# A change to a kernel

A Trainium2 kernel in raw Bass. Each change is traced through the code before it is run; then its result is given, and at the end why.

## The reference

~~~python
import numpy as np
import jax
import jax.numpy as jnp
def _softmax(x, axis=-1):
    return jax.nn.softmax(x, axis=axis)
def _gelu(x):
    return jax.nn.gelu(x, approximate=True)
def _silu(x):
    return jax.nn.silu(x)
def _sigmoid(x):
    return jax.nn.sigmoid(x)
def _layernorm(x, axis=-1, eps=1e-05):
    m = jnp.mean(x, axis=axis, keepdims=True)
    v = jnp.var(x, axis=axis, keepdims=True)
    return (x - m) / jnp.sqrt(v + eps)
def _scatter_add(tgt, idx, src, axis=0):
    return tgt.at[idx].add(src)
def _segment_sum(src, seg, n):
    return jax.ops.segment_sum(src, seg, n)
kernel_name = 'mk_sandwich_d1_jaxref_r4_2ba063'
def setup_inputs(seed: int=0):
    np.random.seed(seed)
    _w = jnp.asarray
    def _L0_attn_setup():
        import jax, jax.numpy as jnp
        import numpy as np
        N_HEAD = 16
        PAGE_SIZE = 64
        ROPE_THETA = 10000.0
        def _rope_tables(T, D, dtype):
            inv = 1.0 / ROPE_THETA ** (np.arange(0, D, 2, dtype=np.float32) / D)
            ang = np.outer(np.arange(T, dtype=np.float32), inv)
            return (jnp.asarray(np.cos(ang), dtype), jnp.asarray(np.sin(ang), dtype))
        def _apply_rope(x, cos, sin):
            x1 = x[..., 0::2]
            x2 = x[..., 1::2]
            c = cos[None, :, None, :]
            s = sin[None, :, None, :]
            out = jnp.stack([x1 * c - x2 * s, x1 * s + x2 * c], axis=-1)
            return out.reshape(x.shape)
        key = jax.random.key(seed)
        ks = jax.random.split(key, 6)
        B, T, E = (2, 512, 256)
        L = E // 2
        sc = lambda fan: 1.0 / np.sqrt(fan)
        return {'x': jax.random.normal(ks[0], (B, T, E), jnp.float32), 'wq': jax.random.normal(ks[1], (E, E), jnp.float32) * sc(E), 'w_down': jax.random.normal(ks[2], (E, L), jnp.float32) * sc(E), 'wk_up': jax.random.normal(ks[3], (L, E), jnp.float32) * sc(L), 'wv_up': jax.random.normal(ks[4], (L, E), jnp.float32) * sc(L), 'wo': jax.random.normal(ks[5], (E, E), jnp.float32) * sc(E)}
    _L0_attn_in = _L0_attn_setup()
    def _L0_ffn_setup():
        import jax, jax.numpy as jnp
        import numpy as np
        D_IN, D_HID = (256, 1024)
        def _ternary(key, shape):
            return jax.random.randint(key, shape, -1, 2).astype(jnp.float32)
        def _tlin(x, w, s):
            return jnp.einsum('bsi,oi->bso', x, w) * s
        key = jax.random.key(seed)
        ks = jax.random.split(key, 12)
        inv = lambda fan: 1.0 / np.sqrt(fan).astype(np.float32)
        return {'x': jax.random.normal(ks[0], (4, 512, D_IN), dtype=jnp.float32), 'w1_w': _ternary(ks[1], (D_HID, D_IN)), 'w1_s': jax.random.uniform(ks[2], (D_HID,), dtype=jnp.float32) * inv(D_IN), 'w2_w': _ternary(ks[3], (D_HID, D_IN)), 'w2_s': jax.random.uniform(ks[4], (D_HID,), dtype=jnp.float32) * inv(D_IN), 'h1_w': _ternary(ks[5], (D_HID, D_HID)), 'h1_s': jax.random.uniform(ks[6], (D_HID,), dtype=jnp.float32) * inv(D_HID), 'h2_w': _ternary(ks[7], (D_HID, D_HID)), 'h2_s': jax.random.uniform(ks[8], (D_HID,), dtype=jnp.float32) * inv(D_HID), 'w3_w': _ternary(ks[9], (D_IN, D_HID)), 'w3_s': jax.random.uniform(ks[10], (D_IN,), dtype=jnp.float32) * inv(D_HID)}
    _L0_ffn_in = _L0_ffn_setup()
    _d = {'L0_attn_x': _L0_attn_in['x'], 'L0_attn_wq': _L0_attn_in['wq'], 'L0_attn_w_down': _L0_attn_in['w_down'], 'L0_attn_wk_up': _L0_attn_in['wk_up'], 'L0_attn_wv_up': _L0_attn_in['wv_up'], 'L0_attn_wo': _L0_attn_in['wo'], 'L0_ffn_w1_w': _L0_ffn_in['w1_w'], 'L0_ffn_w1_s': _L0_ffn_in['w1_s'], 'L0_ffn_w2_w': _L0_ffn_in['w2_w'], 'L0_ffn_w2_s': _L0_ffn_in['w2_s'], 'L0_ffn_h1_w': _L0_ffn_in['h1_w'], 'L0_ffn_h1_s': _L0_ffn_in['h1_s'], 'L0_ffn_h2_w': _L0_ffn_in['h2_w'], 'L0_ffn_h2_s': _L0_ffn_in['h2_s'], 'L0_ffn_w3_w': _L0_ffn_in['w3_w'], 'L0_ffn_w3_s': _L0_ffn_in['w3_s']}
    _x0 = _d['L0_attn_x']
    _d['L0_attn_x'] = jax.random.normal(jax.random.fold_in(jax.random.key(seed), 1), (16, 512, 256), dtype=_x0.dtype)
    del _x0
    return _d
def reference(L0_attn_x, L0_attn_wq, L0_attn_w_down, L0_attn_wk_up, L0_attn_wv_up, L0_attn_wo, L0_ffn_w1_w, L0_ffn_w1_s, L0_ffn_w2_w, L0_ffn_w2_s, L0_ffn_h1_w, L0_ffn_h1_s, L0_ffn_h2_w, L0_ffn_h2_s, L0_ffn_w3_w, L0_ffn_w3_s):
    def _L0_attn_ref(x, wq, w_down, wk_up, wv_up, wo):
        import jax, jax.numpy as jnp
        import numpy as np
        N_HEAD = 16
        PAGE_SIZE = 64
        ROPE_THETA = 10000.0
        def _rope_tables(T, D, dtype):
            inv = 1.0 / ROPE_THETA ** (np.arange(0, D, 2, dtype=np.float32) / D)
            ang = np.outer(np.arange(T, dtype=np.float32), inv)
            return (jnp.asarray(np.cos(ang), dtype), jnp.asarray(np.sin(ang), dtype))
        def _apply_rope(x, cos, sin):
            x1 = x[..., 0::2]
            x2 = x[..., 1::2]
            c = cos[None, :, None, :]
            s = sin[None, :, None, :]
            out = jnp.stack([x1 * c - x2 * s, x1 * s + x2 * c], axis=-1)
            return out.reshape(x.shape)
        B, T, E = x.shape
        H = N_HEAD
        D = E // H
        q = (x @ wq).reshape(B, T, H, D)
        lat = x @ w_down
        k = (lat @ wk_up).reshape(B, T, H, D)
        v = (lat @ wv_up).reshape(B, T, H, D)
        cos, sin = _rope_tables(T, D, x.dtype)
        q = _apply_rope(q, cos, sin)
        k = _apply_rope(k, cos, sin)
        scale = 1.0 / jnp.sqrt(jnp.asarray(D, x.dtype))
        scores = jnp.einsum('bqhd,bkhd->bhqk', q, k) * scale
        pages = jnp.arange(T) // PAGE_SIZE
        allowed = pages[None, :] <= pages[:, None]
        scores = jnp.where(allowed[None, None], scores, jnp.finfo(scores.dtype).min)
        attn = jax.nn.softmax(scores, axis=-1)
        out = jnp.einsum('bhqk,bkhd->bqhd', attn, v).reshape(B, T, E)
        return out @ wo
    def _L0_ffn_ref(x, w1_w, w1_s, w2_w, w2_s, h1_w, h1_s, h2_w, h2_s, w3_w, w3_s):
        import jax, jax.numpy as jnp
        import numpy as np
        D_IN, D_HID = (256, 1024)
        def _ternary(key, shape):
            return jax.random.randint(key, shape, -1, 2).astype(jnp.float32)
        def _tlin(x, w, s):
            return jnp.einsum('bsi,oi->bso', x, w) * s
        h = jax.nn.silu(_tlin(x, w1_w, w1_s)) * _tlin(x, w2_w, w2_s)
        h = jax.nn.gelu(_tlin(h, h1_w, h1_s), approximate=False)
        h = jax.nn.gelu(_tlin(h, h2_w, h2_s), approximate=False)
        return _tlin(h, w3_w, w3_s)
    x = L0_attn_x
    x = x + _layernorm(_L0_attn_ref(_layernorm(x, axis=-1), L0_attn_wq, L0_attn_w_down, L0_attn_wk_up, L0_attn_wv_up, L0_attn_wo), axis=-1)
    x = x + _layernorm(_L0_ffn_ref(_layernorm(x, axis=-1), L0_ffn_w1_w, L0_ffn_w1_s, L0_ffn_w2_w, L0_ffn_w2_s, L0_ffn_h1_w, L0_ffn_h1_s, L0_ffn_h2_w, L0_ffn_h2_s, L0_ffn_w3_w, L0_ffn_w3_s), axis=-1)
    return x
_drawn_inputs = setup_inputs
def setup_inputs(seed=0):
    import zlib
    import numpy as np
    out = dict(_drawn_inputs(seed))
    spreads = {}
    factors = {}
    for name, (base, spread) in spreads.items():
        noise = np.random.default_rng([zlib.crc32(name.encode()), seed]).standard_normal(out[name].shape)
        drawn = base * np.exp(spread * noise) if base else spread * noise
        out[name] = jnp.asarray(drawn.astype(out[name].dtype))
    for name, factor in factors.items():
        out[name] = (out[name] * factor).astype(out[name].dtype)
    return out
~~~

## The kernel

This version passes the check below. Parts that the changes do not touch are left out, as marked.

~~~python
from contextlib import ExitStack
import numpy as np
import concourse.bass as bass
from concourse import mybir
F32 = mybir.dt.float32
BF16 = mybir.dt.bfloat16
F16 = mybir.dt.float16
I32 = mybir.dt.int32
ALU = mybir.AluOpType
ACT = mybir.ActivationFunctionType
AX = mybir.AxisListType
P = 128
B, T, E = 16, 512, 256
L = E // 2
H, D = 16, 16
F = 1024
PAGE = 64
TT = T // P
KE = E // P
KF = F // P
HG = 4
NG = H // HG
VW = D + 1
COL = 32
LOW = 2048.0
S_IN, S_HID = 1.0 / 16, 1.0 / 32
OUT_SCALE = 0.125
SLOTS = 3
EPS = 1e-5
SCALE = float(D) ** -0.5
# ... lines 31 to 40 left out
def program(nc, x, wq, wd, wk, wv, wo, w1, s1, w2, s2, h1, sh1, h2, sh2, w3, s3,
# ... lines 42 to 44 left out
    with ExitStack() as ctx:
        def sb(name, shape, dt=F32):
            return ctx.enter_context(nc.sbuf_tensor(name, shape, dt))
        def sem(name):
            return ctx.enter_context(nc.semaphore(name))
        w1_sb, w2_sb = sb("w1_sb", [P, KE, F]), sb("w2_sb", [P, KE, F])
        h1_sb, h2_sb = sb("h1_sb", [P, KF, F]), sb("h2_sb", [P, KF, F])
        w3_sb = sb("w3_sb", [P, KF, E])
        wq_sb, wo_sb = sb("wq_sb", [P, KE, E]), sb("wo_sb", [P, KE, E])
        wd_sb = sb("wd_sb", [P, KE, L])
        wk_sb, wv_sb = sb("wk_sb", [P, E]), sb("wv_sb", [P, E])
        cos_sb, sin_sb = sb("cos_sb", [P, T]), sb("sin_sb", [P, T])
# ... lines 57 to 63 stand in the diff
        parts = sb("parts", [P, 2, 3, T], BF16)
        mx, mr = sb("mx", [P, TT, H]), sb("mr", [P, TT, H])
        ms = sb("ms", [P, TT, 8, H], BF16)
        rsum = sb("rsum", [P, TT, HG])
        on = sb("on", [P, TT, E])
        x1n, x1o = sb("x1n", [P, TT, E]), sb("x1o", [P, TT, E])
# ... lines 70 to 75 left out
        hid_a, hid_b = sb("hid_a", [P, KF, T]), sb("hid_b", [P, KF, T])
        probs = hid_b[:, :, :].rearrange("p (s h) t -> p s h t", s=2)
        tmp = sb("tmp", [P, 2, T])
        xt = hid_a[:, 0:TT * E // T, :].rearrange("p a (b e) -> p (a b) e", e=E)
        og = rot[:, 1, 1, :]
        mt = parts[0:3 * H, 0, 0, :]
        xnT = rot[:, 0, :, :]
        latT = rot[:, 1, 0, :]
# ... lines 84 to 88 left out
        def f16(tile):
            n = tile.shape[1]
            two = tile.bitcast(F16)
            return two[:, 0:n], two[:, n:2 * n]
        st = [sb(f"st{n}", [P, TT, 6]) for n in range(4)]
        mv = [sb(f"mv{n}", [P, 3, TT]) for n in range(4)]
        rs = [sb(f"rs{n}", [P, TT]) for n in range(4)]
        ps = ctx.enter_context(nc.psum_tensor("ps", [P, 8, T], F32))
        ps_mt = ps[:, 4, :].bitcast(BF16)[:, 0:T]
        weights_in, wffn_in, const_in, pool_const = (sem(n) for n in
                                                     ("weights_in", "wffn_in", "const_in", "pool_const"))
# ... lines 100 to 107 stand in the diff
            sem(n) for n in ("x_in", "xr_in", "stack_in", "mrow_in", "out_done"))
        stats = [sem(f"stats{n}") for n in range(4)]
        rstd = [sem(f"rstd{n}") for n in range(4)]
        xn_ready, x1_kept, x1_part, x1_ready, xn2_ready, y_done, out_ready = (
# ... lines 112 to 119 stand in the diff
            sem(n) for n in ("st_ps", "exp_done", "av_done", "o_sb", "o_ps", "r_done", "on_done"))
        onT_ps, onT_sb, wo_ps, x2T_ps, x2T_sb = (
            sem(n) for n in ("onT_ps", "onT_sb", "wo_ps", "x2T_ps", "x2T_sb"))
        l1_ps, silu_done, g1_done, l2_ps, g2_done, l3_ps, g3_done, w3_ps, w3_used = (
            sem(n) for n in ("l1_ps", "silu_done", "g1_done", "l2_ps", "g2_done", "l3_ps", "g3_done",
                             "w3_ps", "w3_used"))
        def schedule(eng, steps, branch=False, before_general=None):
            def rest(fast):
                steps(1, 0, 2, fast)
                with eng.Fori(2, B - 1) as i:
                    steps(i, i - 1, i + 1, fast)
                steps(B - 1, B - 2, None, fast)
                steps(None, B - 1, None, fast)
            steps(None, None, 0, None)
            steps(0, None, 1, None)
            if not branch:
                rest(None)
                return
            eng.wait_ge(flag_ready, 1)
            found = eng.value_load(flag[0:1, 0:1])
            with eng.If(found < 1):
                rest(True)
            with eng.Else():
                if before_general:
                    before_general()
                rest(False)
        def later(b):
            return not (isinstance(b, int) and b == 0)
        block = ctx.enter_context(nc.Block())
        @block.sync
        def _(sp):
# ... lines 151 to 175 left out
            def load_x(b, f):
# ... lines 177 to 180 left out
                sp.dma_start(xt, batch(x, b)).then_inc(x_in, 16)
            def reload_x(b):
                if later(b):
                    sp.wait_ge(x1_kept, b)
                sp.dma_start(x1n[:], batch(x, b)).then_inc(xr_in, 16)
            def stacks(b):
# ... lines 187 to 193 stand in the diff
                        if n == 1 and later(b):
                            sp.wait_ge(av_done, STEPS * b)
                        for half_ in range(2):
                            sp.wait_ge(scratch_in[half_], 32 * b + 8 * (n + 1))
                        rows = scratch[n // 2].rearrange("c a (d h) t -> (c a d) (h t)", h=H)
                        for at, to, k in Q_STACK if n == 1 else K_STACK:
                            dst = (qs, ks)[n // 2][to * D:(to + k) * D].rearrange("p h t -> p (h t)")
# ... lines 201 to 224 left out
            schedule(sp, steps, True, load_float32)
            sp.wait_ge(out_done, 16 * B)
        @block.gpsimd
        def _(pool):
# ... lines 229 to 243 stand in the diff
                if a is not None and not later(a):
                    pool.wait_ge(bad_summed, 1)
                    nc.gpsimd.partition_all_reduce(bad_all[:], bad_row[:], P, bass.bass_isa.ReduceOp.add
# ... lines 247 to 253 stand in the diff
                if f is not None:
# ... lines 255 to 293 stand in the diff
                    if g >= 2:
                        act.wait_ge(av_done, STEPS * b + g - 1)
                    elif later(b):
                        act.wait_ge(av_done, STEPS * b + g - 1)
                    two = slice(2 * (u % 2), 2 * (u % 2) + 2)
                    nc.scalar.activation(probs[:, g % 2, two, 0:n], ps[:, two, 0:n], ACT.Exp,
                                         scale=SCALE).then_inc(exp_done, 1)
            def evac_onT(b):
                act.wait_ge(onT_ps, b + 1)
                nc.scalar.copy(turned[:], ps[:, 4:6, :]).then_inc(onT_sb, 1)
            def evac_x2T(b, f):
                act.wait_ge(x2T_ps, b + 1)
                if f is not None:
                    act.wait_ge(g2_done, 8 * (f + 1))
                nc.scalar.copy(tmp[:], ps[:, 4:6, :]).then_inc(x2T_sb, 1)
            def evac_mT(b):
                act.wait_ge(mT_ps, b + 1)
# ... lines 311 to 316 stand in the diff
                    act.wait_ge(out_done, 16 * b)
                elif m >= 2:
                    act.wait_ge(g1_done, 8 * b + m - 1)
                else:
                    act.wait_ge(x2_done, 1)
                nc.scalar.activation(tmp[:, m % 2, :], ps[:, 2 * (m % 2), :], ACT.Silu,
                                     scale=s_sb[:, 0, m:m + 1]).then_inc(silu_done, 1)
            def gelu(b, m, ready, n, done, used, before):
# ... lines 325 to 329 left out
                nc.scalar.activation(tmp[:, m % 2, :], ps[:, m % 4, :], ACT.Gelu,
                                     scale=s_sb[:, n, m:m + 1]).then_inc(done, 1)
            def steps(a, f, p, fast):
# ... lines 333 to 363 stand in the diff
                for t in range(TT):
                    nc.vector.bn_stats(st[n][:, t, :], tiles(t)).then_inc(stats[n], 1)
                mean, square = st[n][:, :, 1::3], st[n][:, :, 2::3]
                dve.wait_ge(stats[n], LN * b + TT)
                nc.vector.tensor_tensor(mv[n][:, 0, :], mean[:, :, 0], mean[:, :, 1], ALU.add).then_inc(stats[n], 1)
                nc.vector.tensor_tensor(mv[n][:, 1, :], mean[:, :, 0], mean[:, :, 1], ALU.subtract).then_inc(stats[n], 1)
# ... lines 370 to 387 left out
            def heads_out(b):
                for g in range(NG):
# ... lines 390 to 401 left out
                    dve.wait_ge(r_done, NG * b + g + 1)
                    if g == 0 and later(b):
                        dve.wait_ge(x2T_ps, b)
                    nc.vector.tensor_tensor(
                        on[:, :, g * HG * D:(g + 1) * HG * D].rearrange("p t (h d) -> p t h d", d=D),
# ... lines 407 to 453 stand in the diff
                w_sb, _, k, n, m = chunks[c]
                dve.wait_ge(chunk_in[c % SLOTS], 16 * (c // SLOTS + 1))
                w = arriving[:, c % SLOTS, :].rearrange("p (k n) -> p k n", n=n)
                both = w_sb[:, k:k + m, :].bitcast(F16)
                whole, low = both[:, :, 0:n], both[:, :, n:2 * n]
# ... lines 459 to 464 left out
            def check_scales():
# ... lines 466 to 471 left out
                nc.vector.tensor_reduce(bad[:, len(chunks):len(chunks) + 1],
                                        s_sq[:].rearrange("p a k -> p (a k)"), AX.X, ALU.add).then_inc(scales_seen, 1)
                dve.wait_ge(scales_seen, 4)
                dve.wait_ge(converted, 3 * len(chunks))
# ... lines 476 to 491 stand in the diff
                n = P * (t + 1)
                dve.wait_ge(mx_ps, 32 * b + u + 1)
                two = slice(4 + 2 * (u % 2), 6 + 2 * (u % 2))
                nc.vector.tensor_reduce(mx[:, t, 2 * h2:2 * h2 + 2], ps[:, two, 0:n], AX.X,
                                        ALU.max).then_inc(mx_used, 1)
            def split_max(b):
                dve.wait_ge(mx_used, 32 * (b + 1))
                nc.vector.tensor_scalar(ms[:, :, 0, :], mx[:], -1.0, None, ALU.mult).then_inc(msplit, 1)
                dve.wait_ge(msplit, 4 * b + 1)
                nc.vector.scalar_tensor_tensor(out=mr[:], in0=mx[:], scalar=-1.0, in1=ms[:, :, 0, :],
                                               op0=ALU.mult, op1=ALU.subtract).then_inc(msplit, 1)
                dve.wait_ge(msplit, 4 * b + 2)
                nc.vector.tensor_copy(ms[:, :, 1, :], mr[:]).then_inc(msplit, 1)
                dve.wait_ge(msplit, 4 * b + 3)
                nc.vector.tensor_tensor(ms[:, :, 2, :], mr[:], ms[:, :, 1, :], ALU.subtract).then_inc(msplit, 1)
# ... lines 507 to 518 left out
            def steps(a, f, p, fast):
                if f is not None and not later(f):
                    take_x2(f, fast)
                if p is not None:
                    norm_x(p)
                if a is not None:
# ... lines 525 to 550 stand in the diff
            nc.vector.memset(ms[:], 0.0).then_inc(sums_clear, 1)
            dve.wait_ge(sums_clear, 2)
            dve.wait_ge(weights_in, WEIGHT_LOADS * 16)
            dve.wait_ge(wffn_in, 80)
            schedule(dve, steps, True)
        @block.tensor
        def _(pe):
            def transposes(src, bank):
                for k in range(KE):
                    for t in range(TT):
# ... lines 561 to 583 stand in the diff
                    last = nc.tensor.matmul(ps[:, t // 2, (t % 2) * E:(t % 2 + 1) * E], latT[:, t * P:(t + 1) * P],
                                            wv_sb[:], start=True, stop=True)
                last.then_inc(v_ps, 1)
            def scores(b, gk):
                g, k = gk // TT, gk % TT
# ... lines 589 to 598 left out
            def weigh(b, gk):
# ... lines 600 to 608 left out
                last.then_inc(av_done, 1)
            def turn_group(b, g):
                pe.wait_ge(o_sb, NG * b + g + 1)
                if g or later(b):
                    pe.wait_ge(on_done, NG * b + g)
# ... lines 614 to 620 stand in the diff
                if f_before is not None and later(f_before):
                    pe.wait_ge(w3_used, TT * f_before)
                scores(b, 0)
                for gk in range(STEPS):
# ... lines 625 to 641 stand in the diff
            def gated_in(b, fast):
                pe.wait_ge(x2_done, b + 1)
                for m in range(KF):
                    if m >= 2:
                        pe.wait_ge(gated, 8 * b + m - 1)
                    for w, bank in ((w1_sb, 0), (w2_sb, 1)):
# ... lines 648 to 661 stand in the diff
                pe.wait_ge(on_done, NG * (b + 1))
                transposes(on, 4).then_inc(onT_ps, 1)
                pe.wait_ge(onT_sb, b + 1)
                for t in range(TT):
                    for k in range(KE):
                        last = nc.tensor.matmul(ps[:, 6 + t // 2, (t % 2) * E:(t % 2 + 1) * E],
# ... lines 668 to 679 stand in the diff
                        pe.wait_ge(mx_used, 32 * b + u - 1)
                    for h in range(2):
                        head = 2 * h2 + h
                        last = nc.tensor.matmul(ps[:, 4 + 2 * (u % 2) + h, 0:n],
                                                qs[0:ROW_MAX, head, t * P:(t + 1) * P], ks[0:ROW_MAX, head, 0:n],
                                                start=True, stop=True)
                    last.then_inc(mx_ps, 1)
            def turn_max(b):
                pe.wait_ge(msplit, 4 * (b + 1))
                for t in range(TT):
                    last = nc.tensor.transpose(ps_mt[:, t * P:(t + 1) * P], ms[:, t].rearrange("p r h -> p (r h)"),
                                               idb_sb[:])
# ... lines 692 to 731 stand in the diff
def tables():
    inv = 1.0 / 10000.0 ** (np.arange(0, D, 2, dtype=np.float32) / D)
    ang = np.outer(np.arange(T, dtype=np.float32), inv)
    cos, sin = (np.repeat(f(ang).astype(np.float32).T, H, axis=0) for f in (np.cos, np.sin))
    tile, page = np.arange(T) // P, np.arange(T) // PAGE % 2
# ... lines 737 to 748 left out
    cols = np.arange(E).reshape(H, D // 2, 2).transpose(2, 1, 0).reshape(E)
# ... lines 750 to 756 left out
        h2=np.asarray(L0_ffn_h2_w).T, sh2=per_tile(L0_ffn_h2_s), w3=np.asarray(L0_ffn_w3_w).T,
# ... lines 758 to 767 left out
~~~

## The check

Each version is built for the chip and then run in the instruction-level simulator with its race detector on. The run must end, and the outputs must be finite and agree with the reference within bounds. A version can fail by a data race, a semaphore race, a deadlock, NaN or inf, wrong values, a read of memory that it has not written, or a refusal by the build. The simulator fills memory that was never written with NaN and refuses most reads of bytes that still belong to an earlier tile.

## Change 1, to the kernel above

~~~diff
--- before.py
+++ after.py
@@ -57,7 +57,7 @@
         s_sb = sb("s_sb", [P, 4, KF])
         s3_sb = sb("s3_sb", [P, E])
         id_sb, idb_sb = sb("id_sb", [P, P]), sb("idb_sb", [P, P], BF16)
-        half = sb("half", [P, TT])
+        half, zero = sb("half", [P, TT]), sb("zero", [P, 1])
         qs, ks = sb("qs", [P, H, T], BF16), sb("ks", [P, H, T], BF16)
         v_sb = sb("v_sb", [P, TT, H, VW])
         rot = sb("rot", [P, 2, 2, T])
@@ -100,8 +100,10 @@
         chunk_in = [sem(f"chunk_in{n}") for n in range(SLOTS)]
         converted, scales_seen, bad_summed, bad_total, flag_ready, float32_in = (
             sem(n) for n in ("converted", "scales_seen", "bad_summed", "bad_total", "flag_ready", "float32_in"))
-        gated, split1, split2, split3, split_x, x2_done, gelu2_done, gelu3_done = (
-            sem(n) for n in ("gated", "split1", "split2", "split3", "split_x", "x2_done", "gelu2_done", "gelu3_done"))
+        high1, high2, high3, high_x, left1, left2, left3, left_x = (
+            sem(n) for n in ("high1", "high2", "high3", "high_x", "left1", "left2", "left3", "left_x"))
+        gated, x2_done, gelu2_done, gelu3_done = (
+            sem(n) for n in ("gated", "x2_done", "gelu2_done", "gelu3_done"))
         sums_clear, max_out = sem("sums_clear"), sem("max_out")
         scratch_in = [sem(f"scratch_in{n}") for n in range(2)]
         x_in, xr_in, stack_in, mrow_in, out_done = (
@@ -112,8 +114,7 @@
             sem(n) for n in ("xn_ready", "x1_kept", "x1_part", "x1_ready", "xn2_ready", "y_done", "out_ready"))
         xT_ps, lat_ps, qk_ps, v_ps, xT_sb, lat_sb, v_sbs = (
             sem(n) for n in ("xT_ps", "lat_ps", "qk_ps", "v_ps", "xT_sb", "lat_sb", "v_sbs"))
-        terms, rotated, high_done, rest_done, mid_done, parts_ready = (
-            sem(n) for n in ("terms", "rotated", "high_done", "rest_done", "mid_done", "parts_ready"))
+        terms, rotated, part_steps = (sem(n) for n in ("terms", "rotated", "part_steps"))
         mx_ps, mx_used, msplit, mT_ps, mT_sb = (
             sem(n) for n in ("mx_ps", "mx_used", "msplit", "mT_ps", "mT_sb"))
         st_ps, exp_done, av_done, o_sb, o_ps, r_done, on_done = (
@@ -187,7 +188,7 @@
                 for n in range(4):
                     if n == 0 and later(b):
                         sp.wait_ge(stack_in, STACKS * b)
-                    sp.wait_ge(parts_ready, 4 * b + n + 1)
+                    sp.wait_ge(part_steps, 4 * (4 * b + n + 1))
                     sp.dma_start(scratch[n // 2, :, n % 2].rearrange("c p t -> p c t"),
                                  parts[:, n % 2]).then_inc(scratch_in[n % 2], 16)
                     if n % 2:
@@ -229,15 +230,21 @@
             def inverse_deviation(n, b):
                 pool.wait_ge(stats[n], LN * (b + 1))
                 nc.gpsimd.tensor_tensor(rs[n][:], mv[n][:, 2, :], half[:], ALU.pow).then_inc(rstd[n], 1)
-            def split_rest(b, n):
-                s = n % 2
-                pool.wait_ge(high_done, 4 * b + n + 1)
-                nc.gpsimd.tensor_tensor(rot[:, s, 1, :], rot[:, s, 0, :], parts[:, s, 0, :],
-                                        ALU.subtract).then_inc(rest_done, 1)
-                pool.wait_ge(rest_done, 4 * b + n + 1)
-                pool.wait_ge(mid_done, 4 * b + n + 1)
-                nc.gpsimd.tensor_tensor(parts[:, s, 2, :], rot[:, s, 1, :], parts[:, s, 1, :],
-                                        ALU.subtract).then_inc(parts_ready, 1)
+            def split_rotated(b, n):
+                s, at = n % 2, 16 * b + 4 * n
+                left, term = rot[:, s, 0, :], rot[:, s, 1, :]
+                high, mid, low = (parts[:, s, c, :] for c in range(3))
+                nothing = zero[:].to_broadcast([P, T])
+                if n >= 2 or later(b):
+                    pool.wait_ge(scratch_in[s], 32 * b + 16 * (n // 2))
+                pool.wait_ge(rotated, 4 * b + n + 1)
+                nc.gpsimd.tensor_tensor(high, left, nothing, ALU.add).then_inc(part_steps, 1)
+                pool.wait_ge(part_steps, at + 1)
+                nc.gpsimd.tensor_tensor(term, left, high, ALU.subtract).then_inc(part_steps, 1)
+                pool.wait_ge(part_steps, at + 2)
+                nc.gpsimd.tensor_tensor(mid, term, nothing, ALU.add).then_inc(part_steps, 1)
+                pool.wait_ge(part_steps, at + 3)
+                nc.gpsimd.tensor_tensor(low, term, mid, ALU.subtract).then_inc(part_steps, 1)
             def steps(a, f, p, fast):
                 if p is not None:
                     inverse_deviation(0, p)
@@ -247,7 +254,7 @@
                                                    ).then_inc(bad_total, 1)
                 if p is not None:
                     for n in range(4):
-                        split_rest(p, n)
+                        split_rotated(p, n)
                 if a is not None:
                     inverse_deviation(1, a)
                     inverse_deviation(2, a)
@@ -255,39 +262,36 @@
                     inverse_deviation(3, f)
             nc.gpsimd.memset(half[:], -0.5).then_inc(pool_const, 1)
             nc.gpsimd.memset(v_sb[:], 1.0).then_inc(pool_const, 1)
-            pool.wait_ge(pool_const, 1)
+            nc.gpsimd.memset(zero[:], 0.0).then_inc(pool_const, 1)
+            pool.wait_ge(pool_const, 3)
             schedule(pool, steps)
         @block.scalar
         def _(act):
             def evac_xT(b):
                 act.wait_ge(xT_ps, b + 1)
                 if later(b):
-                    act.wait_ge(parts_ready, 4 * b)
+                    act.wait_ge(part_steps, 16 * b)
                 nc.scalar.copy(xnT, ps[:, 6:8, :]).then_inc(xT_sb, 1)
             def evac_lat(b):
                 act.wait_ge(lat_ps, b + 1)
-                nc.scalar.copy(latT, ps[:, 2, :]).then_inc(lat_sb, 1)
+                nc.scalar.copy(latT, ps[:, 6, :]).then_inc(lat_sb, 1)
             def evac_v(b):
                 act.wait_ge(v_ps, b + 1)
                 if not later(b):
-                    act.wait_ge(pool_const, 2)
+                    act.wait_ge(pool_const, 3)
                 nc.scalar.copy(v_sb[:, :, :, 0:D],
                                ps[:, 0:2, :].rearrange("p a (b h d) -> p (a b) h d", b=2, d=D)).then_inc(v_sbs, 1)
-            def split_high(b, n):
-                s = n % 2
-                act.wait_ge(rotated, 4 * b + n + 1)
-                if n >= 2 or later(b):
-                    act.wait_ge(scratch_in[s], 32 * b + 16 * (n // 2))
-                nc.scalar.copy(parts[:, s, 0, :], rot[:, s, 0, :]).then_inc(high_done, 1)
-                act.wait_ge(rest_done, 4 * b + n + 1)
-                nc.scalar.copy(parts[:, s, 1, :], rot[:, s, 1, :]).then_inc(mid_done, 1)
             def keep_x1(b):
                 act.wait_ge(x1_ready, b + 1)
                 if later(b):
                     act.wait_ge(out_ready, b)
                 nc.scalar.copy(x1o[:], x1n[:]).then_inc(x1_kept, 1)
-            def exps(b):
+            def exps(b, p):
                 for u in range(2 * STEPS):
+                    if p is not None and u == 6:
+                        evac_xT(p)
+                    if p is not None and u == 10:
+                        evac_lat(p)
                     g, k = u // 2, u // 2 % TT
                     n = T - P * k
                     act.wait_ge(st_ps, 2 * STEPS * b + u + 1)
@@ -311,6 +315,9 @@
                 if later(b):
                     act.wait_ge(mrow_in, 16 * b)
                 nc.scalar.copy(mt, ps_mt[0:3 * H]).then_inc(mT_sb, 1)
+            def high(b, m, ready, dst, scale, done):
+                act.wait_ge(ready, 8 * b + m + 1)
+                nc.scalar.mul(f16(dst[:, m, :])[0], tmp[:, m % 2, :], scale).then_inc(done, 1)
             def silu(b, m):
                 act.wait_ge(l1_ps, 8 * b + m + 1)
                 if m < 2 and later(b):
@@ -333,31 +340,38 @@
                 if f is not None:
                     keep_x1(f)
                 if a is not None:
-                    exps(a)
-                if p is not None:
+                    exps(a, p)
+                elif p is not None:
                     evac_xT(p)
                     evac_lat(p)
-                    evac_v(p)
-                for m in range(KF):
-                    if f is not None:
-                        silu(f, m)
-                    if p is not None and m % 2 == 1:
-                        split_high(p, m // 2)
+                if f is not None:
+                    silu(f, 0)
+                    for m in range(KF):
+                        if m + 1 < KF:
+                            silu(f, m + 1)
+                        if fast:
+                            high(f, m, gated, hid_a, 1.0, high1)
                 if a is not None:
                     evac_onT(a)
+                if p is not None:
+                    evac_v(p)
                 if f is not None:
                     for m in range(KF):
                         gelu(f, m, l2_ps, 2, gelu2_done, g2_done, (g1_done, 8 * (f + 1)))
+                        if fast:
+                            high(f, m, gelu2_done, hid_b, 1.0, high2)
                 if a is not None:
                     evac_x2T(a, f)
                 if f is not None:
                     for m in range(KF):
                         gelu(f, m, l3_ps, 3, gelu3_done, g3_done,
                              (g2_done, 8 * (f + 1)) if a is None else (x2_done, a + 1))
+                        if fast:
+                            high(f, m, gelu3_done, hid_a, OUT_SCALE, high3)
                 if p is not None:
                     evac_mT(p)
             act.wait_ge(wffn_in, 80)
-            schedule(act, steps)
+            schedule(act, steps, True)
         @block.vector
         def _(dve):
             def mean_variance(n, b, tiles):
@@ -407,47 +421,42 @@
                         heads[:, :, :, 0:D], rsum[:].unsqueeze(3).to_broadcast([P, TT, HG, D]),
                         ALU.mult).then_inc(on_done, 1)
             def rotate(b, n):
-                s, bank = n % 2, 4 + 2 * (n // 2)
+                s, bank = n % 2, (4, 2)[n // 2]
                 dve.wait_ge(qk_ps, 2 * b + n // 2 + 1)
                 if n == 0:
                     dve.wait_ge(v_ps, b + 1)
                 if n >= 2:
-                    dve.wait_ge(parts_ready, 4 * b + n - 1)
+                    dve.wait_ge(part_steps, 4 * (4 * b + n - 1))
                 first, second = ((cos_sb, sin_sb), (sin_sb, cos_sb))[n % 2]
                 nc.vector.tensor_tensor(rot[:, s, 0, :], ps[:, bank, :], first[:], ALU.mult).then_inc(terms, 1)
                 nc.vector.tensor_tensor(rot[:, s, 1, :], ps[:, bank + 1, :], second[:], ALU.mult).then_inc(terms, 1)
                 dve.wait_ge(terms, 8 * b + 2 * n + 2)
                 nc.vector.tensor_tensor(rot[:, s, 0, :], rot[:, s, 0, :], rot[:, s, 1, :],
                                         (ALU.subtract, ALU.add)[n % 2]).then_inc(rotated, 1)
-            def split(src, high, low, scale, steps_done, at, done):
-                nc.vector.tensor_scalar(high, src, scale, None, ALU.mult).then_inc(steps_done, 1)
-                dve.wait_ge(steps_done, at + 1)
+            def low_part(src, high, low, scale, left, at, done):
                 nc.vector.scalar_tensor_tensor(out=src, in0=src, scalar=scale, in1=high, op0=ALU.mult,
-                                               op1=ALU.subtract).then_inc(steps_done, 1)
-                dve.wait_ge(steps_done, at + 2)
+                                               op1=ALU.subtract).then_inc(left, 1)
+                dve.wait_ge(left, at)
                 nc.vector.tensor_scalar(low, src, LOW, None, ALU.mult).then_inc(done, 1)
-            def gate(b, m, fast):
+            def gate(b, m):
                 dve.wait_ge(silu_done, 8 * b + m + 1)
-                dst = tmp[:, m % 2, :]
-                nc.vector.scalar_tensor_tensor(out=dst, in0=ps[:, 2 * (m % 2) + 1, :],
+                nc.vector.scalar_tensor_tensor(out=tmp[:, m % 2, :], in0=ps[:, 2 * (m % 2) + 1, :],
                                                scalar=s_sb[:, 1, m:m + 1], in1=tmp[:, m % 2, :],
                                                op0=ALU.mult, op1=ALU.mult).then_inc(gated, 1)
-                dve.wait_ge(gated, 8 * b + m + 1)
+            def take(b, m, fast, ready, high_done, dst, scale, left, done):
                 if fast:
-                    split(dst, *f16(hid_a[:, m, :]), 1.0, split1, 16 * b + 2 * m, g1_done)
+                    dve.wait_ge(high_done, 8 * b + m + 1)
+                    low_part(tmp[:, m % 2, :], *f16(dst[:, m, :]), scale, left, 8 * b + m + 1, done)
                 else:
-                    nc.vector.tensor_copy(hid_a[:, m, :], dst).then_inc(g1_done, 1)
-            def take(b, m, fast, ready, dst, scale, steps_done, done):
-                dve.wait_ge(ready, 8 * b + m + 1)
-                if fast:
-                    split(tmp[:, m % 2, :], *f16(dst[:, m, :]), scale, steps_done, 16 * b + 2 * m, done)
-                else:
+                    dve.wait_ge(ready, 8 * b + m + 1)
                     nc.vector.tensor_copy(dst[:, m, :], tmp[:, m % 2, :]).then_inc(done, 1)
             def take_x2(b, fast):
                 dve.wait_ge(x2T_sb, b + 1)
                 if fast:
                     both = turned[:].bitcast(F16)
-                    split(tmp[:], both[:, :, 0:T], both[:, :, T:2 * T], 1.0, split_x, 2 * b, x2_done)
+                    nc.vector.tensor_copy(both[:, :, 0:T], tmp[:]).then_inc(high_x, 1)
+                    dve.wait_ge(high_x, b + 1)
+                    low_part(tmp[:], both[:, :, 0:T], both[:, :, T:2 * T], 1.0, left_x, b + 1, x2_done)
                 else:
                     nc.vector.tensor_copy(turned[:], tmp[:]).then_inc(x2_done, 1)
             def convert(c):
@@ -476,16 +485,19 @@
                 nc.vector.tensor_reduce(bad_row[:], bad[:, 0:len(chunks) + 1], AX.X, ALU.add).then_inc(bad_summed, 1)
                 dve.wait_ge(bad_total, 1)
                 nc.vector.tensor_copy(flag[:], bad_all[0:1, :]).then_inc(flag_ready, 1)
-            def attn_norms(b):
+            def proj(t):
+                return ps[:, 6 + t // 2, (t % 2) * E:(t % 2 + 1) * E]
+            def attn_stats(b):
                 dve.wait_ge(wo_ps, b + 1)
-                proj = lambda t: ps[:, 6 + t // 2, (t % 2) * E:(t % 2 + 1) * E]
                 mean_variance(1, b, proj)
+            def add_attn(b):
                 normalise(1, b, lambda t: on[:, t, :], proj, x1_part)
                 dve.wait_ge(x1_part, TT * (b + 1))
                 dve.wait_ge(xr_in, 16 * (b + 1))
                 nc.vector.tensor_tensor(x1n[:], x1n[:], on[:], ALU.add).then_inc(x1_ready, 1)
                 dve.wait_ge(x1_ready, b + 1)
                 mean_variance(2, b, lambda t: x1n[:, t, :])
+            def norm_x1(b):
                 normalise(2, b, lambda t: on[:, t, :], lambda t: x1n[:, t, :], xn2_ready)
             def head_max(b, h2, t):
                 u = TT * h2 + t
@@ -525,26 +537,40 @@
                     heads_out(a)
                     if not later(a):
                         check_scales()
+                def taken(n, m):
+                    if f is not None:
+                        ready, high_done, dst, left, done = ((gated, high1, hid_a, left1, g1_done),
+                                                             (gelu2_done, high2, hid_b, left2, g2_done),
+                                                             (gelu3_done, high3, hid_a, left3, g3_done))[n]
+                        take(f, m, fast, ready, high_done, dst, OUT_SCALE if fast and n == 2 else 1.0, left, done)
+                if f is not None:
+                    gate(f, 0)
+                    for m in range(KF):
+                        if m + 1 < KF:
+                            gate(f, m + 1)
+                        taken(0, m)
+                if p is not None:
+                    for n in range(4):
+                        rotate(p, n)
+                between = {0: attn_stats, 1: add_attn, 3: norm_x1}
                 for m in range(KF):
-                    if f is not None:
-                        gate(f, m, fast)
-                    if p is not None and m % 2 == 1:
-                        rotate(p, m // 2)
-                if a is not None:
-                    attn_norms(a)
-                if f is not None:
-                    for m in range(KF):
-                        take(f, m, fast, gelu2_done, hid_b, 1.0, split2, g2_done)
+                    taken(1, m)
+                    if a is not None and m in between:
+                        between[m](a)
                 if a is not None and later(a):
                     take_x2(a, fast)
                 for m in range(KF):
                     if p is not None:
-                        for t in range(TT):
-                            head_max(p, m, t)
-                    if f is not None:
-                        take(f, m, fast, gelu3_done, hid_a, OUT_SCALE if fast else 1.0, split3, g3_done)
+                        head_max(p, m, 0)
+                        head_max(p, m, 1)
+                    if m:
+                        taken(2, m - 1)
+                    if p is not None:
+                        head_max(p, m, 2)
+                        head_max(p, m, 3)
                 if p is not None:
                     split_max(p)
+                taken(2, KF - 1)
                 if f is not None:
                     ffn_norm(f, fast)
             nc.vector.memset(ps[:, 4, :], 0.0).then_inc(sums_clear, 1)
@@ -561,23 +587,25 @@
                         last = nc.tensor.transpose(ps[:, bank + k, t * P:(t + 1) * P],
                                                    src[:, t, k * P:(k + 1) * P], id_sb[:])
                 return last
-            def project(b, a):
+            def turn_x(b):
                 pe.wait_ge(xn_ready, TT * (b + 1))
                 transposes(xt, 6).then_inc(xT_ps, 1)
+            def latents(b):
                 pe.wait_ge(xT_sb, b + 1)
                 for k in range(KE):
-                    last = nc.tensor.matmul(ps[:, 2, :], wd_sb[:, k, :], xnT[:, k, :], start=(k == 0), stop=(k == KE - 1))
+                    last = nc.tensor.matmul(ps[:, 6, :], wd_sb[:, k, :], xnT[:, k, :], start=(k == 0), stop=(k == KE - 1))
                 last.then_inc(lat_ps, 1)
-                if a is not None:
-                    pe.wait_ge(on_done, NG * (a + 1))
-                for half_ in range(2):
+            def project(b, f):
+                if f is not None:
+                    pe.wait_ge(gated, 8 * (f + 1))
+                pe.wait_ge(lat_sb, b + 1)
+                for odd in range(2):
                     for k in range(KE):
-                        last = nc.tensor.matmul(ps[:, 4 + half_, :], wq_sb[:, k, half_ * P:(half_ + 1) * P], xnT[:, k, :],
+                        last = nc.tensor.matmul(ps[:, 4 + odd, :], wq_sb[:, k, odd * P:(odd + 1) * P], xnT[:, k, :],
                                                 start=(k == 0), stop=(k == KE - 1))
                 last.then_inc(qk_ps, 1)
-                pe.wait_ge(lat_sb, b + 1)
-                for half_ in range(2):
-                    last = nc.tensor.matmul(ps[:, 6 + half_, :], wk_sb[:, half_ * P:(half_ + 1) * P], latT,
+                for odd in range(2):
+                    last = nc.tensor.matmul(ps[:, 2 + odd, :], wk_sb[:, odd * P:(odd + 1) * P], latT,
                                             start=True, stop=True)
                 last.then_inc(qk_ps, 1)
                 for t in range(TT):
@@ -614,7 +642,7 @@
                 for t in range(TT):
                     last = nc.tensor.transpose(ps[:, 5, t * P:(t + 1) * P], og[:, t * P:(t + 1) * P], id_sb[:])
                 last.then_inc(o_ps, 1)
-            def attention(b, f_before):
+            def attention(b, f_before, p):
                 pe.wait_ge(stack_in, STACKS * (b + 1))
                 pe.wait_ge(mrow_in, 16 * (b + 1))
                 pe.wait_ge(v_sbs, b + 1)
@@ -625,17 +653,23 @@
                     if gk + 1 < STEPS:
                         scores(b, gk + 1)
                     weigh(b, gk)
+                    if p is not None and gk == 1:
+                        turn_x(p)
+                    if p is not None and gk == 3:
+                        latents(p)
                     if gk % TT == 1 and gk > TT:
                         turn_group(b, gk // TT - 1)
                 turn_group(b, NG - 1)
-            def products(out_, w, cols, src, tokens, fast, weights_first=True):
+            def products(out_, w, cols, src, tokens, fast, weights_first=True, halves=(0, 1)):
                 pairs = []
                 for k in range(src.shape[1]):
                     if fast:
                         pairs += list(zip(f16(w[:, k, :]), f16(src[:, k, :])))
                     else:
                         pairs.append((w[:, k, :], src[:, k, :]))
-                for n, (w_k, src_k) in enumerate(pairs):
+                steps_ = list(enumerate(pairs))
+                some = steps_[len(pairs) * halves[0] // 2:len(pairs) * (halves[-1] + 1) // 2]
+                for n, (w_k, src_k) in some:
                     lhs, rhs = (w_k[:, cols], src_k[:, tokens]) if weights_first else (src_k[:, tokens], w_k[:, cols])
                     last = nc.tensor.matmul(out_, lhs, rhs, start=(n == 0), stop=(n == len(pairs) - 1))
                 return last
@@ -648,14 +682,17 @@
                         last = products(ps[:, 2 * (m % 2) + bank, :], w, slice(m * P, (m + 1) * P),
                                         turned, slice(0, T), fast)
                     last.then_inc(l1_ps, 1)
-            def hidden(b, m, w, src, ready, own, done, fast):
-                pe.wait_ge(ready, 8 * (b + 1))
-                if m >= 4:
-                    pe.wait_ge(own, 8 * b + m - 3)
-                products(ps[:, m % 4, :], w, slice(m * P, (m + 1) * P), src, slice(0, T), fast).then_inc(done, 1)
-            def output(b, fast):
+            def hidden(b, m, w, src, ready, own, done, fast, halves=(0, 1)):
+                if 0 in halves:
+                    pe.wait_ge(ready, 8 * (b + 1))
+                    if m >= 4:
+                        pe.wait_ge(own, 8 * b + m - 3)
+                last = products(ps[:, m % 4, :], w, slice(m * P, (m + 1) * P), src, slice(0, T), fast, halves=halves)
+                if 1 in halves:
+                    last.then_inc(done, 1)
+            def output(b, fast, tiles):
                 pe.wait_ge(g3_done, 8 * (b + 1))
-                for t in range(TT):
+                for t in tiles:
                     products(ps[:, t, 0:E], w3_sb, slice(0, E), hid_a, slice(t * P, (t + 1) * P), fast,
                              weights_first=False).then_inc(w3_ps, 1)
             def attn_out(b):
@@ -668,12 +705,15 @@
                                                 turned[:, k, t * P:(t + 1) * P], wo_sb[:, k, :],
                                                 start=(k == 0), stop=(k == KE - 1))
                 last.then_inc(wo_ps, 1)
-            def turn_x2(b):
+            def turn_x2(b, f, p):
                 pe.wait_ge(xn2_ready, TT * (b + 1))
+                if p is not None:
+                    pe.wait_ge(terms, 8 * (p + 1))
                 transposes(on, 4).then_inc(x2T_ps, 1)
-            def max_scores(b, h2):
+                pe.wait_ge(x2T_sb, b + 1)
+            def max_scores(b, h2, tiles):
                 pe.wait_ge(stack_in, STACKS * (b + 1))
-                for t in range(TT):
+                for t in tiles:
                     u = TT * h2 + t
                     n = P * (t + 1)
                     if u >= 2 or later(b):
@@ -692,40 +732,45 @@
                 last.then_inc(mT_ps, 1)
             def steps(a, f, p, fast):
                 if a is not None:
-                    attention(a, f)
-                if p is not None:
-                    project(p, a)
+                    attention(a, f, p)
+                elif p is not None:
+                    turn_x(p)
+                    latents(p)
                 if f is not None:
                     if a is None:
-                        pe.wait_ge(w3_used, TT * f)
+                        if later(f):
+                            pe.wait_ge(w3_used, TT * f)
                     else:
                         pe.wait_ge(exp_done, 2 * STEPS * (a + 1))
+                    gated_in(f, fast)
+                if a is not None:
+                    attn_out(a)
+                if p is not None:
+                    project(p, f)
+                if f is not None:
                     if p is not None:
                         pe.wait_ge(v_sbs, p + 1)
                         pe.wait_ge(lat_sb, p + 1)
-                    gated_in(f, fast)
-                if a is not None:
-                    if p is not None:
-                        pe.wait_ge(terms, 8 * (p + 1))
-                    attn_out(a)
-                if f is not None:
                     for m in range(KF):
+                        if p is not None and m == 2:
+                            pe.wait_ge(terms, 8 * (p + 1))
                         hidden(f, m, h1_sb, hid_a, g1_done, gelu2_done, l2_ps, fast)
                 if a is not None:
-                    turn_x2(a)
-                    pe.wait_ge(x2T_sb, a + 1)
+                    turn_x2(a, f, p)
+                if p is not None:
+                    pe.wait_ge(terms, 8 * (p + 1))
                 for m in range(KF):
-                    if f is not None:
-                        hidden(f, m, h2_sb, hid_b, g2_done, gelu3_done, l3_ps, fast)
-                    if p is not None:
-                        if m == 0 and a is None:
-                            pe.wait_ge(terms, 8 * (p + 1))
-                        max_scores(p, m)
+                    for half_ in range(2):
+                        if p is not None:
+                            max_scores(p, m, range(2 * half_, 2 * half_ + 2))
+                        if f is not None:
+                            hidden(f, m, h2_sb, hid_b, g2_done, gelu3_done, l3_ps, fast, (half_,))
+                if f is not None:
+                    output(f, fast, range(0, 2))
                 if p is not None:
                     turn_max(p)
-                    pe.wait_ge(mT_sb, p + 1)
-                if f is not None:
-                    output(f, fast)
+                if f is not None:
+                    output(f, fast, range(2, TT))
             pe.wait_ge(sums_clear, 1)
             pe.wait_ge(weights_in, WEIGHT_LOADS * 16)
             schedule(pe, steps, True, lambda: pe.wait_ge(float32_in, 80))
~~~

### Trace

1. Hunks in order.
- `zero` [P,1] is added. Semaphores `split*`, `high_done`, `rest_done`, `mid_done` and `parts_ready` give way to `high1..x`, `left1..x` and `part_steps`.
- SP `stacks` waits on `part_steps`.
- Pool performs the whole bf16 split of `rot` into `parts`; a third memset raises `pool_const` to 3.
- ACT: latents are read from bank 6; `evac_xT`/`evac_lat` move inside `exps`; new `high` writes the fp16 high halves; ACT takes the `flag` branch.
- DVE: K is read from banks 2,3; `low_part`, `gate`, `take`, `take_x2` change; norms and maxima are reordered.
- PE: `project` is divided into `turn_x`, `latents`, `project`; `products`/`hidden` run in halves; `output` runs in two parts; waits move.

2. Semaphores and `part_steps`. Eight names go and nine come, a net growth of one. Split n of batch b starts at 16b+4n and adds four. SP waits `4 * (4 * b + n + 1)`: b=0,n=0 gives 4, b=1,n=2 gives 28, b=15,n=3 gives 256. Rotate n=2 waits 4(4b+1), the end of split 0. ACT waits 16b. Only Pool increments it, with a wait between a split's dependent steps. No mismatch.

3. Pool operands. `zero[:].to_broadcast([P, T])` is an SBUF fp32 operand of one value per partition, written before `pool.wait_ge(pool_const, 3)`. `left`, `term` and `parts` are in SBUF, so Pool never touches PSUM. `high` = bf16(left+0), `term` = left-high, `mid` = bf16(term), `low` = term-mid: the same three parts as before. Each Pool instruction works on the same partitions, and waits separate the steps.

4. Can Pool overwrite `parts` too early? The DMA read of slot s is covered by `scratch_in[s], 32 * b + 16 * (n // 2)`: n=2 waits 32b+16. Plane 0 of slot 0 is also `mt`, written by ACT and read by the `max_out` DMA, for which the mrow DMA waits. PE `attention(a)` waits `mrow_in, 16 * (b + 1)` before project(p); v_ps then gates `rotate`, and `rotated` gates Pool. The old mt is finished.

5. Can `exps` and PE block each other? PE: scores(0), scores(1), weigh(0), scores(2), weigh(1), turn_x(p). ACT reaches u=6 after exps 0..5, all from scores 0..2, and waits `xT_ps`. PE needs only exps 0..3 for weigh(1), so turn_x is issued. It waits `xn_ready`, from `norm_x(p)` at DVE's step start, before `heads_out`. Next PE does scores(3), weigh(2), scores(4), which needs at most exps 6,7, then weigh(3) and latents, which waits `xT_sb`. ACT handles u=8,9 from scores(4), then evac_lat at u=10. No cycle. In step (None,None,0) both take the `elif`.

6. Is `rot` free then? `xnT` is rot[:,0], `latT` rot[:,1,0], and `og` rot[:,1,1], which is disjoint. evac_xT(p) waits 16p, all earlier Pool splits. `rotate(p,0)` waits `v_ps, b + 1`, after every matmul reading xnT and latT. Closed.

7. Banks 6,7. turn_x writes them after the previous max_scores: attention's mrow_in wait follows turn_max, which follows msplit and thus all mx_used. Latents rewrites bank 6 after `xT_sb`. attn_out writes 6,7 after `onT_sb`; evac_onT stands behind evac_lat on ACT, whose queue the Trainium skill gives as strict FIFO. The explicit `lat_sb` wait comes only in `project`. Does that leave attn_out exposed? By then attention has consumed exps beyond u=10, and evac_onT's read follows evac_lat's in that FIFO, so the bank 6 read is over.

8. Banks 0..5 in `project`. V uses 0,1 and K 2,3. With f, `gated, 8 * (f + 1)` shows all gates have read their banks, and each gate waits silu_done. Without f and with a=0, attn_out's `on_done` follows all weighings, hence all exps. Q uses 4,5; attn_out waited `onT_sb` after its transposes there. Afterwards hidden m=0 waits `v_sbs`, m=2 waits `terms, 8 * (p + 1)`, turn_x2 waits the same, and so does the point before max_scores. Four rotations of two terms give 8. Closed.

9. Removed `mT_sb` wait. turn_max writes bank 4. Its next PE writer is in the next step's attention, behind `mrow_in, 16 * (b + 1)`. The mrow DMA's own wait is left out of the print, but it ships what the `max_out` DMA copied out of `mt`, which evac_mT writes.

10. Gate loop. ACT: silu(0), silu(1), high(0), silu(2), high(1). silu(2) waits g1_done 8b+1, from low(0), which needs high(0), already issued. DVE: gate(0), gate(1), take(0), gate(2). gate(1) needs silu(1), issued before high(0). Last: silu(7) waits 8b+6, takes 0..5, whose highs are issued. tmp slot m%2 is reused only after take(m-2). PE gated_in(7) waits gated 6. No cycle.

11. `high` and `low_part`. ACT reads tmp and fills the first fp16 half; DVE waits `high_done` 8b+m+1 before overwriting tmp in place, then `left` 8b+m+1 before the low half. For layer 3 both sides use OUT_SCALE when fast. Does high1 overwrite `xt` (hid_a planes 0,1) before PE reads it? evac_xT's wait on xT_ps precedes silu on ACT; the general path's DVE copy follows silu_done. hid_b overlaps probs, but l2_ps follows all weighings. Layer 3 writes hid_a after ACT has seen all l2_ps. take_x2 runs b=0 at the first f step and later b afterwards, so `high_x` and `left_x` at b+1 match.

12. ACT branch. `flag_ready` comes from check_scales in step (0,None,1), which needs Pool's bad_total; Pool reaches it after inverse_deviation(0,1). ACT waits only after that step. Steps with f set always have fast True or False.

13. Middle phase. ACT runs evac_onT, evac_v, then gelu; PE issues attn_out, project, then hidden. evac_v needs v_ps, which needs gated and lat_sb, both earlier. DVE rotates before attn_stats; Pool finishes the splits before inverse_deviation(1,a), needed by add_attn at m=1. By then ACT may wait g2_done, but Pool's splits depend only on rotate and SP. Progress holds.

14. Halves. Fast: 16 pairs, slices [0:8] and [8:16]; general: [0:4] and [4:8]. start falls only at n=0, stop only at the last. max_scores between them touches banks 4..7, so the open group in m%4 keeps its bits. Order: max(m,2) needs head(m,0); max(m+1,0) needs head(m,2), behind take(2,m-1), already produced. At the end output waits g3_done 8(b+1); DVE does split_max first, needing 32 mx_used, all issued. Then take(2,7), output, turn_max. No cycle.

15. Weighing. The riskiest new access is the early xT/latent traffic through banks 6,7 and `rot` during attention; it closes with `act.wait_ge(part_steps, 16 * b)`, `pe.wait_ge(xT_sb, b + 1)` and the mrow_in wait. SP's step order and load_x's waits are left out; what is visible supports them. No fault was found, so the forecast is a pass.

Verdict before the run: it passes the check (chance of passing: 83 in 100).

### Result

The version passed the check.

## Why change 1 passed

A near version gave wrong values:

~~~text
output 0 (16, 512, 256): relative error 9.000e-01 (under 2e-2 is asked for); farthest at (4, 336, 152): 5.072164535522461 for -3.780255079269409
~~~

From that version to this one (the hunks that bear on the fault; 6 others are left out):

~~~diff
--- before.py
+++ after.py
@@ -272,8 +272,8 @@
                 if later(b):
                     act.wait_ge(part_steps, 16 * b)
-                nc.scalar.copy(xnT, ps[:, 0:2, :]).then_inc(xT_sb, 1)
+                nc.scalar.copy(xnT, ps[:, 6:8, :]).then_inc(xT_sb, 1)
             def evac_lat(b):
                 act.wait_ge(lat_ps, b + 1)
-                nc.scalar.copy(latT, ps[:, 2, :]).then_inc(lat_sb, 1)
+                nc.scalar.copy(latT, ps[:, 6, :]).then_inc(lat_sb, 1)
             def evac_v(b):
                 act.wait_ge(v_ps, b + 1)
@@ -287,6 +287,10 @@
                     act.wait_ge(out_ready, b)
                 nc.scalar.copy(x1o[:], x1n[:]).then_inc(x1_kept, 1)
-            def exps(b):
+            def exps(b, p):
                 for u in range(2 * STEPS):
+                    if p is not None and u == 6:
+                        evac_xT(p)
+                    if p is not None and u == 10:
+                        evac_lat(p)
                     g, k = u // 2, u // 2 % TT
                     n = T - P * k
@@ -337,5 +341,8 @@
                     keep_x1(f)
                 if a is not None:
-                    exps(a)
+                    exps(a, p)
+                elif p is not None:
+                    evac_xT(p)
+                    evac_lat(p)
                 if f is not None:
                     silu(f, 0)
@@ -348,6 +355,4 @@
                     evac_onT(a)
                 if p is not None:
-                    evac_xT(p)
-                    evac_lat(p)
                     evac_v(p)
                 if f is not None:
@@ -578,13 +588,16 @@
                                                    src[:, t, k * P:(k + 1) * P], id_sb[:])
                 return last
-            def project(b, f):
+            def turn_x(b):
                 pe.wait_ge(xn_ready, TT * (b + 1))
-                if f is not None:
-                    pe.wait_ge(gated, 8 * (f + 1))
-                transposes(xt, 0).then_inc(xT_ps, 1)
+                transposes(xt, 6).then_inc(xT_ps, 1)
+            def latents(b):
                 pe.wait_ge(xT_sb, b + 1)
                 for k in range(KE):
-                    last = nc.tensor.matmul(ps[:, 2, :], wd_sb[:, k, :], xnT[:, k, :], start=(k == 0), stop=(k == KE - 1))
+                    last = nc.tensor.matmul(ps[:, 6, :], wd_sb[:, k, :], xnT[:, k, :], start=(k == 0), stop=(k == KE - 1))
                 last.then_inc(lat_ps, 1)
+            def project(b, f):
+                if f is not None:
+                    pe.wait_ge(gated, 8 * (f + 1))
+                pe.wait_ge(lat_sb, b + 1)
                 for odd in range(2):
                     for k in range(KE):
@@ -631,5 +643,5 @@
                     last = nc.tensor.transpose(ps[:, 5, t * P:(t + 1) * P], og[:, t * P:(t + 1) * P], id_sb[:])
                 last.then_inc(o_ps, 1)
-            def attention(b, f_before):
+            def attention(b, f_before, p):
                 pe.wait_ge(stack_in, STACKS * (b + 1))
                 pe.wait_ge(mrow_in, 16 * (b + 1))
@@ -642,8 +654,12 @@
                         scores(b, gk + 1)
                     weigh(b, gk)
+                    if p is not None and gk == 1:
+                        turn_x(p)
+                    if p is not None and gk == 3:
+                        latents(p)
                     if gk % TT == 1 and gk > TT:
                         turn_group(b, gk // TT - 1)
                 turn_group(b, NG - 1)
-            def products(out_, w, cols, src, tokens, fast, weights_first=True):
+            def products(out_, w, cols, src, tokens, fast, weights_first=True, halves=(0, 1)):
                 pairs = []
                 for k in range(src.shape[1]):
@@ -712,5 +733,8 @@
             def steps(a, f, p, fast):
                 if a is not None:
-                    attention(a, f)
+                    attention(a, f, p)
+                elif p is not None:
+                    turn_x(p)
+                    latents(p)
                 if f is not None:
                     if a is None:
~~~

The rule comes from the code's own aliasing. `xt` is `hid_a[:, 0:TT * E // T, :]`, that is planes 0 and 1 of `hid_a`. The next batch's normalised input must be transposed before layer 1 writes those planes.

In the passing version, `attention` calls `turn_x(p)` at `gk == 1`, and ACT runs `evac_xT(p)`, with `act.wait_ge(xT_ps, b + 1)`, inside `exps`, ahead of `silu(f, 0)` and every `high`. DVE's `low_part`, or its copy on the general path, comes behind `silu_done`. So the transposes finish first.

The near version ran `transposes(xt, 0)` inside `project`, after `gated_in(f)` and after `pe.wait_ge(gated, 8 * (f + 1))`. `gated` 8 needs `silu(f, 7)`, which needs `g1_done` 8f+6, so planes 0 and 1 already held batch f's gated hidden values. Every wait was met and the accesses were ordered, so no race or deadlock followed, only finite wrong values.

By the code, batches 2 to 15 would be hit, since their `p` steps also have `f`. The message fits: relative error 9.000e-01, farthest point in batch 4. It names no buffer; the overwrite is read from the code, whose waits force it on every schedule.

On a chip. No chip run of this version is shown, and a pass in the simulator leaves that open.

The trace in hindsight. The forecast was right. Step 11 decided it: it asked whether `high1` overwrites `xt` and closed this with `evac_xT`'s wait on `xT_ps` ahead of `silu`. Step 15 ranked banks 6,7 and `rot` as riskiest, though it named the early xT move that also protects `xt`.

Step 7 is false in "The explicit `lat_sb` wait comes only in `project`": `steps` also has `pe.wait_ge(lat_sb, p + 1)` before the layer-2 loop. Both stand after `attn_out`, so its ACT-order argument is still needed and holds.

Steps 5 and 9 rest on the left-out bodies of `scores` and `weigh`, step 13 on the left-out waits of `gelu`, and step 15 on SP's unseen order. The pass settles those doubts for the simulator only.

To carry over. When a projection is moved past a layer in a software pipeline, look up every alias of its source: a wait that proves the PSUM banks free (`gated`) can at the same time prove that the source has already been overwritten.
